# A change to a kernel

A Trainium2 kernel in Tile. Each change is traced through the code before it is run; then its result is given, and at the end why.

## The inputs

From the reference program:

~~~python
kernel_name = 'mk_seq_postln_d1_jaxref_r8_310f0e'
~~~

The reference program's inputs, by name, type and shape:

~~~text
L0_attn_x: float32 [16, 512, 128]
L0_attn_Wq: float32 [128, 128]
L0_attn_Wk: float32 [128, 128]
L0_attn_Wv: float32 [128, 128]
L0_attn_Wo: float32 [128, 128]
L0_attn_G1: float32 [128, 8]
L0_attn_G2: float32 [8, 128]
L0_attn_gamma: float32 [128]
L0_attn_beta: float32 [128]
L0_attn_theta: float32 [16, 1, 8]
L0_ffn_router_w: float32 [8, 128]
L0_ffn_rg: float32 [8, 128, 512]
L0_ffn_ru: float32 [8, 128, 512]
L0_ffn_rd: float32 [8, 512, 128]
L0_ffn_sg: float32 [128, 1024]
L0_ffn_su: float32 [128, 1024]
L0_ffn_sd: float32 [1024, 128]
~~~

## The kernel

This version passes the check below. Lines that stand in the diff are not repeated here, as marked.

~~~python
import math
from contextlib import ExitStack
import concourse.bass as bass
import concourse.tile as tile
from concourse import mybir
from concourse.bass import ds, ts
from concourse.masks import make_identity
from concourse._compat import with_exitstack
F32 = mybir.dt.float32
I32 = mybir.dt.int32
AF = mybir.ActivationFunctionType
ALU = mybir.AluOpType
AX = mybir.AxisListType
PSUM = bass.MemoryType.PSUM
DRAM = bass.MemoryType.DRAM
ORDERED = {mybir.EngineType.PE, mybir.EngineType.Activation, mybir.EngineType.DVE, mybir.EngineType.Pool}
P = 128
B, N, D = 16, 512, 128
NC = N // P
T = B * N
NT = T // P
E, CAP, IR, IS = 8, 1280, 512, 1024
NS = CAP // P
NSLOT = E * CAP
LN_EPS = 1e-5
RMS_EPS = 2.0 ** -23
FLT_MIN = 2.0 ** -126
C1 = 6.28125
C2 = 2029.0 / 2 ** 20
C3 = 2.0 * math.pi - C1 - C2
MAGIC = 1.5 * 2.0 ** 23
PI_BELOW = 3.141592
@with_exitstack
def tile_kernel(
    ctx: ExitStack,
    tc: tile.TileContext,
    x: bass.AP,
    xt: bass.AP,
    wqkv: bass.AP,
    wo: bass.AP,
    g1t: bass.AP,
    g2: bass.AP,
    gamma: bass.AP,
    beta: bass.AP,
    theta: bass.AP,
    router_t: bass.AP,
    rg: bass.AP,
    ru: bass.AP,
    rd: bass.AP,
    sg: bass.AP,
    su: bass.AP,
    sd: bass.AP,
    out: bass.AP,
):
    nc = tc.nc
    outv = out.rearrange("(t p) d -> p t d", p=P)
# ... lines 57 to 63 stand in the diff
    ident = keep.tile([P, P], F32, name="ident")
    make_identity(nc, ident)
    neghalf = keep.tile([P, NT], F32, name="neghalf")
    nc.gpsimd.memset(neghalf, -0.5)
    x1 = keep.tile([P, NT, D], F32, name="x1")
    x1T = keep.tile([P, T], F32, name="x1T")
    base = x1T.rearrange("p (t d) -> p t d", d=D)
    ms = keep.tile([P, NT], F32, name="ms")
    logits = keep.tile([P, NT, E], F32, name="logits")
    wts = keep.tile([P, 2, NT], F32, name="wts")
    idx = keep.tile([P, 2, NT], I32, name="idx")
    sg_sb = keep.tile([P, IS], F32, name="sg_sb")
    su_sb = keep.tile([P, IS], F32, name="su_sb")
    sd_sb = keep.tile([P, IS // P, D], F32, name="sd_sb")
    def ln_stats(src, mv, n):
        st = small.tile([P, n, 6], F32, tag="st", name="st")
        for c in range(n):
            nc.vector.bn_stats(st[:, c, :], src[:, c, :])
        for c in range(n):
            nc.vector.bn_aggr(mv[:, c, :], st[:, c, :])
    def rstd_of(var, n, eps):
        ve = small.tile([P, n], F32, tag="ve", name="ve")
        nc.vector.tensor_scalar(ve, var, eps, None, ALU.add)
        r = small.tile([P, n], F32, tag="rstd", name="rstd")
        nc.gpsimd.tensor_tensor(r, ve, neghalf[:, :n], ALU.pow)
# ... lines 89 to 99 stand in the diff
            sl = sp.tile([P, N], F32, tag="sl", name=f"sl_{b}_{i}")
            nc.scalar.activation(sl, pg, AF.Silu)
            h["s", i] = sl
        def up_half(i):
# ... lines 104 to 119 stand in the diff
                nc.vector.tensor_tensor(base[:, t, :], pd, x1[:, t, :], ALU.add)
        for i in range(IS // P):
            up.append(lambda i=i: gate_half(i))
            up.append(lambda i=i: up_half(i))
        for c in range(NC):
            for k in range(2):
                down.append(lambda c=c, k=k: down_half(c, k))
        return up, down
    down_of = {}
    def shared_order(seqs, psum):
        steps, behind = [], []
        for b in seqs:
            up, down = shared_steps(b, psum)
            down_of[b] = down
            steps += [(b, f) for f in up[:4]] + behind + [(b, f) for f in up[4:]]
# ... lines 135 to 148 stand in the diff
        xs, xts = {}, {}
# ... lines 150 to 164 stand in the diff
        nc.scalar.dma_start(wo_sb, wo)
        rw_sb = cst.tile([P, E], F32, name="rw_sb")
        nc.scalar.dma_start(rw_sb, router_t)
        gam = cst.tile([P, D], F32, name="gam")
        nc.scalar.dma_start(gam, gamma.partition_broadcast(P))
# ... lines 170 to 176 stand in the diff
        cst_tok = cst.tile([P, NC, 2, 16, 2, 8], F32, name="cst_tok")
# ... lines 178 to 211 stand in the diff
        )
        bmask = cst.tile([P, 64], F32, name="bmask")
        nc.gpsimd.memset(bmask, 1.0)
        nc.gpsimd.affine_select(
            bmask, bmask, pattern=[[-16, 8], [0, 8]], compare_op=ALU.is_ge, fill=0.0, base=0, channel_multiplier=1
        )
        nc.gpsimd.affine_select(
            bmask, bmask, pattern=[[16, 8], [0, 8]], compare_op=ALU.is_ge, fill=0.0, base=15, channel_multiplier=-1
        )
        rowi = cst.tile([P, 1], I32, name="rowi")
        nc.gpsimd.iota(rowi, pattern=[[0, 1]], base=0, channel_multiplier=1)
        nc.vector.tensor_scalar(rowi, rowi, 16, None, ALU.bitwise_and)
        bitf = cst.tile([P, 1], F32, name="bitf")
        nc.vector.tensor_copy(bitf, rowi)
        par = cst.tile([P, 2], F32, name="par")
        nc.vector.tensor_scalar(par[:, 0:1], bitf, -1.0 / 16, 1.0, ALU.mult, ALU.add)
        nc.vector.tensor_scalar(par[:, 1:2], bitf, 1.0 / 16, None, ALU.mult)
        expi = cst.tile([P, E], I32, name="expi")
        nc.gpsimd.iota(expi, pattern=[[1, E]], base=0, channel_multiplier=0)
        expf = cst.tile([P, E], F32, name="expf")
        nc.vector.tensor_copy(expf, expi)
        first = cst.tile([P, E], F32, name="first")
        nc.vector.tensor_scalar(first, expf, -1.0, float(E), ALU.mult, ALU.add)
        startrow = cst.tile([P, E], F32, name="startrow")
# ... lines 236 to 250 stand in the diff
            pq = ps_w.tile([P, 4, D], F32, tag="w", name=f"pq_{t}")
            nc.tensor.matmul(
                pq.rearrange("p a d -> p (a d)"), xts[b][:, ts(c, P)], W.rearrange("p a d -> p (a d)"),
                start=True, stop=True,
            )
            qk = wk2.tile([P, 2 * D], F32, tag="qk", name=f"qk_{t}")
            nc.scalar.activation(qk, pq[:, 0:2, :].rearrange("p a d -> p (a d)"), AF.Silu)
            if c == 0:
                gates[b] = wk2.tile([P, NC, D], F32, tag="gate", name=f"gate_{b}")
            nc.scalar.activation(gates[b][:, c, :], pq[:, 3, :], AF.Tanh, scale=0.5)
# ... lines 261 to 267 stand in the diff
                cst_tok[:, c].rearrange("p a h s d -> p (a h) s d"),
                ALU.mult,
            )
        def turn_over(t):
            hat = hats[t]
            pt = ps_w.tile([P, 2, 2, P], F32, tag="w", name=f"pt_{t}")
# ... lines 274 to 345 stand in the diff
            po = ps_w.tile([P, NC, D], F32, tag="w", name=f"po_{b}")
            for c in range(NC):
                nc.tensor.matmul(po[:, c, :], oT[:, ts(c, P)], wo_sb, start=True, stop=True)
            o = wk1.tile([P, NC, D], F32, tag="o", name=f"o_{b}")
            nc.vector.scalar_tensor_tensor(o, gate, 1.0, po, ALU.add, ALU.mult)
            nc.gpsimd.tensor_tensor(x_sb, x_sb, bet.unsqueeze(1).to_broadcast([P, NC, D]), ALU.add)
            yield
            mv = small.tile([P, NC, 2], F32, tag="mv", name="mv")
            ln_stats(o, mv, NC)
            r = rstd_of(mv[:, :, 1], NC, LN_EPS)
            yield
            w = wk1.tile([P, NC, D], F32, tag="w", name=f"w_{b}")
            for c in range(NC):
                nc.vector.scalar_tensor_tensor(
                    w[:, c, :], o[:, c, :], mv[:, c, 0:1], gam, ALU.subtract, ALU.mult
                )
            for c in range(NC):
                nc.vector.scalar_tensor_tensor(
                    w[:, c, :], w[:, c, :], r[:, c : c + 1], x_sb[:, c, :], ALU.mult, ALU.add
                )
            mv2 = small.tile([P, NC, 2], F32, tag="mv2", name="mv2")
            ln_stats(w, mv2, NC)
            r2 = rstd_of(mv2[:, :, 1], NC, LN_EPS)
            yield
            nb = small.tile([P, NC], F32, tag="nb", name="nb")
            nc.vector.scalar_tensor_tensor(nb, mv2[:, :, 0], -1.0, r2, ALU.mult, ALU.mult)
            nc.vector.tensor_tensor(ms[:, mine], r2, r2, ALU.mult)
            nc.vector.tensor_tensor(ms[:, mine], ms[:, mine], mv2[:, :, 1], ALU.mult)
            for c in range(NC):
                nc.scalar.activation(
                    x1[:, b * NC + c, :], w[:, c, :], AF.Identity, bias=nb[:, c : c + 1], scale=r2[:, c : c + 1]
                )
            yield
            px1 = ps_w.tile([P, N], F32, tag="w", name=f"px1_{b}")
            for c in range(NC):
                nc.tensor.transpose(px1[:, ts(c, P)], x1[:, b * NC + c, :], ident)
            nc.scalar.copy(x1T[:, ts(b, N)], px1)
            yield
            plg = ps_w.tile([P, NC, E], F32, tag="w", name=f"plg_{b}")
            for c in range(NC):
                nc.tensor.matmul(plg[:, c, :], x1T[:, ds(b * N + c * P, P)], rw_sb, start=True, stop=True)
            nc.vector.tensor_copy(logits[:, mine, :], plg)
        def route(b0, b1):
            t0, n = b0 * NC, (b1 - b0) * NC
            mine = slice(t0, t0 + n)
            def wide(name):
                return rp.tile([P, n, E], F32, tag=name, name=f"{name}_{b0}")
            def narrow(name):
                return rp.tile([P, n], F32, tag=name, name=f"{name}_{b0}")
            def by_token(t):
                return t.unsqueeze(2).to_broadcast([P, n, E])
            def by_expert(t):
# ... lines 398 to 437 stand in the diff
            self_ = sel.rearrange("p t e -> p (t e)")
# ... lines 439 to 465 stand in the diff
                out=xg_dram[:, :],
                out_offset=bass.IndirectOffsetOnAxis(ap=idx[:, k, t : t + 1], axis=0),
                in_=x1[:, t, :],
                in_offset=None,
                bounds_check=NSLOT - 1,
                oob_is_err=False,
            )
            tc.declare_no_dep(i.ins, group="scatter", reason="rows of different slots")
            tc.add_to_no_dep_group("scatter", i.ins)
        scatters = []
        def psum_a(kind):
            return ps_w, "w"
        feed = shared_order(range(NA), psum_a)
        ready = {}
        turns, todo = [], []
        def advance(gens):
# ... lines 482 to 536 stand in the diff
            rg_sb = wp.tile([P, IR], F32, tag="rg", name=f"rg_{e}")
            nc.sync.dma_start(rg_sb, rg[e])
            ru_sb = wp.tile([P, IR], F32, tag="ru", name=f"ru_{e}")
            nc.sync.dma_start(ru_sb, ru[e])
            rd_sb = wp.tile([P, IR // P, D], F32, tag="rd", name=f"rd_{e}")
            nc.sync.dma_start(rd_sb, rd[e].rearrange("(c p) d -> p c d", p=P))
            xg = wp.tile([P, NS, D], F32, tag="xg", name=f"xg_{e}")
# ... lines 544 to 550 stand in the diff
            return rg_sb, ru_sb, rd_sb, xgT
        ready = rows_of(0)
        for e in range(E):
            rg_sb, ru_sb, rd_sb, xgT = ready
            y = ep.tile([P, NS, D], F32, tag="y", name=f"y_{e}")
            for o0, n in parts:
                h = ep.tile([P, IR // P, N], F32, tag="eh", name=f"eh_{e}_{o0}")
                for i in range(IR // P):
                    pg = ps_g.tile([P, N], F32, tag="g", name=f"peg_{e}_{o0}_{i}")
                    nc.tensor.matmul(pg[:, :n], rg_sb[:, ts(i, P)], xgT[:, ds(o0, n)], start=True, stop=True)
                    pu = ps_g.tile([P, N], F32, tag="u", name=f"peu_{e}_{o0}_{i}")
                    nc.tensor.matmul(pu[:, :n], ru_sb[:, ts(i, P)], xgT[:, ds(o0, n)], start=True, stop=True)
                    sl = esp.tile([P, N], F32, tag="sl", name=f"esl_{e}_{o0}_{i}")
                    nc.scalar.activation(sl[:, :n], pg[:, :n], AF.Silu)
                    nc.vector.tensor_tensor(h[:, i, :n], sl[:, :n], pu[:, :n], ALU.mult)
                if o0 == parts[-1][0] and e + 1 < E:
                    ready = rows_of(e + 1)
                pd = ps_d.tile([P, NC, D], F32, tag="d", name=f"ped_{e}_{o0}")
                for c in range(n // P):
                    for i in range(IR // P):
                        nc.tensor.matmul(
                            pd[:, c, :], h[:, i, ts(c, P)], rd_sb[:, i, :],
                            start=(i == 0), stop=(i == IR // P - 1),
                        )
                nc.scalar.copy(y[:, o0 // P : (o0 + n) // P, :], pd[:, : n // P, :])
            nc.scalar.dma_start(y_dram[ts(e, CAP), :].rearrange("(c p) d -> p c d", p=P), y)
        pairs, stats, outs = {}, {}, {}
        def gather(t):
            pairs[t] = ys = gp.tile([P, 2, D], F32, tag="y", name=f"y_{t}")
            for k in range(2):
                nc.gpsimd.indirect_dma_start(
                    out=ys[:, k, :],
                    out_offset=None,
                    in_=y_dram[:, :],
                    in_offset=bass.IndirectOffsetOnAxis(ap=idx[:, k, t : t + 1], axis=0),
                    bounds_check=NSLOT,
                    oob_is_err=False,
                )
        def add_up(t):
            ys = pairs.pop(t)
            for k in range(2):
                nc.vector.scalar_tensor_tensor(
                    base[:, t, :], ys[:, k, :], wts[:, k, t : t + 1], base[:, t, :], ALU.mult, ALU.add
                )
            lot = lot_of[t]
            if t == lot[0]:
                stats[lot] = small.tile([P, NC, 2], F32, tag="mv", name="mv")
            ln_stats(base[:, t : t + 1, :], stats[lot][:, t - lot[0] : t - lot[0] + 1, :], 1)
        def root(lot):
            n = lot[1] - lot[0]
            outs[lot] = rstd_of(stats[lot][:, :n, 1], n, LN_EPS)
        def put_out(lot):
            n = lot[1] - lot[0]
            mv, rs = stats.pop(lot), outs.pop(lot)
            nb = small.tile([P, n], F32, tag="nb", name="nb")
            nc.vector.scalar_tensor_tensor(nb, mv[:, :n, 0], -1.0, rs, ALU.mult, ALU.mult)
            res = fp.tile([P, n, D], F32, tag="res", name=f"res_{lot[0]}")
            for c in range(n):
# ... lines 609 to 615 stand in the diff
            return (ps_d, "d") if kind == "d" else (ps_g, kind)
        with tc.manual_schedule(engines=ORDERED):
            steps = shared_order(range(NA, B), psum_c)
            downs = {b: 0 for b in range(NA, B)}
            LAG = 8
# ... lines 621 to 627 stand in the diff
                    if f in down_of[b]:
                        downs[b] += 1
                if g < NT and s >= 3 * g:
                    gather(g)
                    at[g] = s
                    g += 1
                if a < NT and a in at and s >= at[a] + LAG and (
                    a // NC < NA or downs[a // NC] >= 2 * (a % NC) + 2
                ):
                    add_up(a)
                    lot = lot_of[a]
# ... lines 639 to 650 stand in the diff
    import concourse.bacc as _bacc
    import concourse.tile as _tile
    from concourse import mybir as _mybir
    from concourse.bass_utils import run_bass_kernel_spmd as _run
    a = {k.removeprefix("L0_").removeprefix("attn_").removeprefix("ffn_"): _np.asarray(v) for k, v in inputs.items()}
    arrays = {
        "x": a["x"],
        "xt": a["x"].transpose(0, 2, 1),
        "wqkv": _np.concatenate([a["Wq"], a["Wk"], a["Wv"]], axis=1),
        "wo": a["Wo"],
        "g1t": a["G1"].T,
        "g2": a["G2"],
        "gamma": a["gamma"],
        "beta": a["beta"],
        "theta": a["theta"].reshape(128),
        "router_t": a["router_w"].T,
        "rg": a["rg"],
        "ru": a["ru"],
        "rd": a["rd"],
        "sg": a["sg"],
        "su": a["su"],
        "sd": a["sd"],
    }
    arrays = {k: _np.ascontiguousarray(v) for k, v in arrays.items()}
    nc = _bacc.Bacc("TRN2", target_bir_lowering=False, num_devices=1)
    args = [
        nc.dram_tensor(k, v.shape, _mybir.dt.from_np(v.dtype), kind="ExternalInput").ap()
        for k, v in arrays.items()
    ]
    o = nc.dram_tensor("o", (T, D), _mybir.dt.float32, kind="ExternalOutput").ap()
    with _tile.TileContext(nc) as tc:
        tile_kernel(tc, *args, o)
    r = _run(nc, [arrays], core_ids=[0])
    return r.results[0]["o"].reshape(B, N, D)
~~~

## The check

Each version is built for the chip and then run in the instruction-level simulator with its race detector on. The run must end, and the outputs must be finite and agree with the reference within bounds. A version can fail by a data race, a semaphore race, a deadlock, NaN or inf, wrong values, a read of memory that it has not written, or a refusal by the build. The simulator fills memory that was never written with NaN and refuses most reads of bytes that still belong to an earlier tile. Tile gives a tile its slot at its first write; tiles of one tag take their slots in the order in which the code first writes them, while other ready work may be reordered; a deadlock over slots is found when the kernel is built. The race detector takes semaphore waits and drains, with what follows from them, as order. Queue order serves between TensorE's matmuls and transposes, except in the row-tile case below; on another engine it does not order a compute instruction's write after an earlier compute instruction's read, whatever the distance. It also counts as data races, when nothing orders them, two engines on one PSUM bank and 32-partition quadrant, reads included; two matmuls from different row tiles of one tiling mode into one bank and quadrant; and two Pool instructions in which different Q7 cores both read or both write the same 16 partitions, the cores being counted from each operand's start partition. A wait on an engine's compute instruction covers its earlier compute instructions. Most reads of SBUF or PSUM bytes last written under another tensor's name are refused, padding included.

## Change 1, to the kernel above

~~~diff
--- before.py
+++ after.py
@@ -57,7 +57,7 @@
     keep = ctx.enter_context(tc.tile_pool(name="keep", bufs=1))
     dram = ctx.enter_context(tc.tile_pool(name="dram", bufs=1, space=DRAM))
     small = ctx.enter_context(tc.tile_pool(name="small", bufs=4))
-    hp = ctx.enter_context(tc.tile_pool(name="hid", bufs=2))
+    hp = ctx.enter_context(tc.tile_pool(name="hid", bufs=3))
     sp = ctx.enter_context(tc.tile_pool(name="sil", bufs=2))
     xg_dram = dram.tile([NSLOT, D], F32, name="xg_dram")
     y_dram = dram.tile([NSLOT + P, D], F32, name="y_dram")
@@ -89,11 +89,12 @@
         return r
     def shared_steps(b, psum):
         h = {}
+        half = IS // P // 2
         up, down = [], []
         seq = x1T[:, ts(b, N)]
         def gate_half(i):
-            if i == 0:
-                h[0] = hp.tile([P, IS // P, N], F32, tag="h", name=f"h_{b}")
+            if i % half == 0:
+                h[i // half] = hp.tile([P, half, N], F32, tag="h", name=f"h_{b}_{i}")
             pool, tag = psum("g")
             pg = pool.tile([P, N], F32, tag=tag, name=f"pg_{b}_{i}")
             nc.tensor.matmul(pg, sg_sb[:, ts(i, P)], seq, start=True, stop=True)
@@ -104,16 +105,15 @@
             pool, tag = psum("u")
             pu = pool.tile([P, N], F32, tag=tag, name=f"pu_{b}_{i}")
             nc.tensor.matmul(pu, su_sb[:, ts(i, P)], seq, start=True, stop=True)
-            nc.vector.tensor_tensor(h[0][:, i, :], h.pop(("s", i)), pu, ALU.mult)
+            nc.vector.tensor_tensor(h[i // half][:, i % half, :], h.pop(("s", i)), pu, ALU.mult)
         def down_half(c, k):
             if k == 0:
                 pool, tag = psum("d")
                 h["d"] = pool.tile([P, D], F32, tag=tag, name=f"pd_{b}_{c}")
             pd = h["d"]
-            n = IS // P // 2
-            for i in range(k * n, k * n + n):
+            for i in range(k * half, k * half + half):
                 nc.tensor.matmul(
-                    pd, h[0][:, i, ts(c, P)], sd_sb[:, i, :], start=(i == 0), stop=(i == IS // P - 1)
+                    pd, h[k][:, i - k * half, ts(c, P)], sd_sb[:, i, :], start=(i == 0), stop=(i == IS // P - 1)
                 )
             if k == 1:
                 t = b * NC + c
@@ -135,14 +135,15 @@
             behind = [(b, f) for f in down]
         return steps + behind
     NA = 7
-    groups = [(0, 4), (4, 8), (8, 11), (11, 13), (13, 15), (15, 16)]
+    groups = [(0, 3), (3, 6), (6, 9), (9, 12), (12, 14), (14, 16)]
     with ExitStack() as ph:
         cst = ph.enter_context(tc.tile_pool(name="cst", bufs=1))
         wk1 = ph.enter_context(tc.tile_pool(name="wk1", bufs=1))
         wk2 = ph.enter_context(tc.tile_pool(name="wk2", bufs=2))
-        wk3 = ph.enter_context(tc.tile_pool(name="wk3", bufs=3))
-        xp = ph.enter_context(tc.tile_pool(name="xp", bufs=4))
-        etp = ph.enter_context(tc.tile_pool(name="etp", bufs=8))
+        wk4 = ph.enter_context(tc.tile_pool(name="wk4", bufs=4))
+        wk6 = ph.enter_context(tc.tile_pool(name="wk6", bufs=6))
+        xp = ph.enter_context(tc.tile_pool(name="xp", bufs=3))
+        etp = ph.enter_context(tc.tile_pool(name="etp", bufs=4))
         rp = ph.enter_context(tc.tile_pool(name="route", bufs=1))
         ps_e = ph.enter_context(tc.tile_pool(name="ps_e", bufs=4, space=PSUM))
         ps_w = ph.enter_context(tc.tile_pool(name="ps_w", bufs=4, space=PSUM))
@@ -150,15 +151,16 @@
         def load_x(b):
             xts[b] = xT = wk2.tile([P, N], F32, tag="xT", name=f"xT_{b}")
             nc.sync.dma_start(xT, xt[b])
+        def load_x_tok(b):
             xs[b] = x_sb = xp.tile([P, NC, D], F32, tag="x_sb", name=f"x_{b}")
             nc.sync.dma_start(x_sb, x[b].rearrange("(c p) d -> p c d", p=P))
-        th_sb = cst.tile([P, D], F32, name="th_sb")
+        th_sb = wk2.tile([P, D], F32, tag="qk", name="th_sb")
         nc.sync.dma_start(th_sb, theta.partition_broadcast(P))
         W = cst.tile([P, 4, D], F32, name="W")
         nc.scalar.dma_start(W[:, 0:3, :], wqkv.rearrange("p (a d) -> p a d", d=D))
-        g1t_sb = cst.tile([8, D], F32, name="g1t_sb")
+        g1t_sb = wk2.tile([8, D], F32, tag="dm", name="g1t_sb")
         nc.scalar.dma_start(g1t_sb, g1t)
-        g2_sb = cst.tile([8, D], F32, name="g2_sb")
+        g2_sb = wk2.tile([8, D], F32, tag="dm", name="g2_sb")
         nc.scalar.dma_start(g2_sb, g2)
         load_x(0)
         wo_sb = cst.tile([P, D], F32, name="wo_sb")
@@ -170,7 +172,7 @@
         bet = cst.tile([P, D], F32, name="bet")
         nc.scalar.dma_start(bet, beta.partition_broadcast(P))
         load_x(1)
-        posi = cst.tile([P, NC], I32, name="posi")
+        posi = small.tile([P, NC], I32, tag="nb", name="posi")
         nc.gpsimd.iota(posi, pattern=[[P, NC]], base=0, channel_multiplier=1)
         pos = cst.tile([P, NC], F32, name="pos")
         nc.vector.tensor_copy(pos, posi)
@@ -178,34 +180,43 @@
         ang0 = wk1.tile([P, NC, D], F32, tag="o", name="ang0")
         for c in range(NC):
             nc.vector.tensor_scalar(ang0[:, c, :], th_sb, pos[:, c : c + 1], None, ALU.mult)
-        for s, (phase, turn) in enumerate([(math.pi / 2, 0.25), (0.0, 0.0)]):
-            k = wk2.tile([P, NC, D], F32, tag="oT", name="kturn")
-            nc.vector.tensor_scalar(k, ang0, 1.0 / (2.0 * math.pi), turn, ALU.mult, ALU.add)
-            nc.vector.tensor_scalar(k, k, MAGIC, MAGIC, ALU.add, ALU.subtract)
-            ang = wk1.tile([P, NC, D], F32, tag="w", name="ang")
-            last = ang0
-            for c in (C1, C2, C3):
-                nc.vector.scalar_tensor_tensor(ang, k, -c, last, ALU.mult, ALU.add)
-                last = ang
-            nc.vector.tensor_scalar(ang, ang, phase, -PI_BELOW, ALU.add, ALU.max)
-            nc.vector.tensor_scalar(ang, ang, PI_BELOW, None, ALU.min)
-            for c in range(NC):
-                nc.scalar.activation(
-                    cst_tok[:, c, 0, :, s, :], ang[:, c, :].rearrange("p (h d) -> p h d", d=8), AF.Sin
-                )
-        nc.vector.tensor_copy(
-            cst_tok[:, :, 1].rearrange("p c h s d -> p c (h s d)"), cst_tok[:, :, 0].rearrange("p c h s d -> p c (h s d)")
-        )
+        for c0, c1 in ((0, 1), (1, NC)):
+            for s, (phase, turn) in enumerate([(math.pi / 2, 0.25), (0.0, 0.0)]):
+                part = slice(c0, c1)
+                kf = wk2.tile([P, NC, D], F32, tag="oT", name="kturn")
+                k = kf[:, part, :]
+                nc.vector.tensor_scalar(k, ang0[:, part, :], 1.0 / (2.0 * math.pi), turn, ALU.mult, ALU.add)
+                nc.vector.tensor_scalar(k, k, MAGIC, MAGIC, ALU.add, ALU.subtract)
+                angf = wk2.tile([P, NC, D], F32, tag="gate", name="ang")
+                ang = angf[:, part, :]
+                last = ang0[:, part, :]
+                for c in (C1, C2, C3):
+                    nc.vector.scalar_tensor_tensor(ang, k, -c, last, ALU.mult, ALU.add)
+                    last = ang
+                nc.vector.tensor_scalar(ang, ang, phase, -PI_BELOW, ALU.add, ALU.max)
+                nc.vector.tensor_scalar(ang, ang, PI_BELOW, None, ALU.min)
+                for c in range(c0, c1):
+                    nc.scalar.activation(
+                        cst_tok[:, c, 0, :, s, :], angf[:, c, :].rearrange("p (h d) -> p h d", d=8), AF.Sin
+                    )
+            nc.vector.tensor_copy(
+                cst_tok[:, c0:c1, 1].rearrange("p c h s d -> p c (h s d)"),
+                cst_tok[:, c0:c1, 0].rearrange("p c h s d -> p c (h s d)"),
+            )
         pg = ps_w.tile([P, D], F32, tag="w", name="pg12")
         nc.tensor.matmul(pg, g1t_sb, g2_sb, start=True, stop=True)
         nc.vector.tensor_copy(W[:, 3, :], pg)
         nc.vector.tensor_scalar(wo_sb, wo_sb, 0.5, None, ALU.mult)
         ones = cst.tile([P, P], F32, name="ones")
         nc.vector.memset(ones, 1.0)
-        causal = cst.tile([P, P], F32, name="causal")
+        causal = wk4.tile([P, P], F32, tag="kT", name="causal")
         nc.gpsimd.affine_select(
             causal, ones, pattern=[[1, P]], compare_op=ALU.is_ge, fill=0.0, base=0, channel_multiplier=-1
         )
+        causal2 = cst.tile([P, 64], F32, name="causal2")
+        for u in range(2):
+            part = slice(64 * u, 64 * u + 64)
+            nc.vector.tensor_copy(causal2[part, :], causal[part, part])
         tri = cst.tile([P, P], F32, name="tri")
         nc.gpsimd.affine_select(
             tri, ones, pattern=[[1, P]], compare_op=ALU.is_gt, fill=0.0, base=0, channel_multiplier=-1
@@ -236,15 +247,13 @@
         nc.vector.tensor_scalar(startrow, expf, float(CAP), float(-NSLOT), ALU.mult, ALU.add)
         count = cst.tile([P, E], F32, name="count")
         nc.vector.memset(count, 0.0)
-        NVP = 4
+        NVP = 6
         vpads = []
         for i in range(NVP):
             vp = cst.tile([P, 4, 4, 40], F32, name=f"vpad{i}")
             nc.gpsimd.memset(vp, 0.0)
             vpads.append(vp)
-        zer = cst.tile([P, D], F32, name="zer")
-        nc.vector.memset(zer, 0.0)
-        nc.sync.dma_start(y_dram[ds(NSLOT, P), :], zer)
+        nc.sync.dma_start(y_dram[ds(NSLOT, P), :], vpads[-1].rearrange("p a b d -> p (a b d)")[:, :D])
         hats, qkt, ets, states, gates, oTs = {}, {}, {}, {}, {}, {}
         def project(t):
             b, c = divmod(t, NC)
@@ -261,7 +270,7 @@
             nc.scalar.copy(
                 vpads[t % NVP][:, :, :, 0:8], pq[:, 2, :].rearrange("p (a b d) -> p a b d", a=4, b=4)
             )
-            hats[t] = hat = wk2.tile([P, 2, 2 * D], F32, tag="hat", name=f"hat_{t}")
+            hats[t] = hat = wk4.tile([P, 2, 2 * D], F32, tag="hat", name=f"hat_{t}")
             nc.vector.tensor_tensor(
                 hat.rearrange("p a (h s d) -> p (a h) s d", s=2, d=8),
                 qk.rearrange("p (h d) -> p h d", d=8).unsqueeze(2).to_broadcast([P, 32, 2, 8]),
@@ -274,72 +283,115 @@
             for a in range(2):
                 for s in range(2):
                     nc.tensor.transpose(pt[:, a, s, :], hat[:, a, ts(s, P)], ident)
-            kT = wk2.tile([P, 2, P], F32, tag="kT", name=f"kT_{t}")
+            kT = wk4.tile([P, 2, P], F32, tag="kT", name=f"kT_{t}")
             nc.scalar.copy(kT, pt[:, 1])
-            q2 = wk2.tile([P, 2, 2, P], F32, tag="q2", name=f"q2_{t}")
+            q2 = wk4.tile([P, 2, 2, P], F32, tag="q2", name=f"q2_{t}")
             for j in range(2):
                 nc.scalar.activation(q2[:, :, j, :], pt[:, 0], AF.Copy, scale=par[:, j : j + 1])
-            qT = wk3.tile([P, 2, P], F32, tag="qT", name=f"qT_{t}")
+            qT = wk6.tile([P, 2, P], F32, tag="qT", name=f"qT_{t}")
             nc.scalar.copy(qT, pt[:, 0])
             qkt[t] = (kT, q2, qT)
-        def remember(t):
-            b, c = divmod(t, NC)
-            hat = hats.pop(t)
-            if c + 1 == NC:
-                return
-            vp = vpads[t % NVP]
-            pst = ps_w.tile([P, 2, 64], F32, tag="w", name=f"pst_{t}")
-            for s in range(2):
-                nc.tensor.matmul(
-                    pst[:, s, :], hat[:, 1, ts(s, P)], vp[:, 2 * s : 2 * s + 2, :, 0:8], start=True, stop=True
-                )
-            states[t] = new = wk3.tile([P, 2, 64], F32, tag="state", name=f"state_{t}")
-            mask = bmask.unsqueeze(1).to_broadcast([P, 2, 64])
-            if c == 0:
-                nc.vector.tensor_tensor(new, pst, mask, ALU.mult)
-            else:
-                add = wk2.tile([P, 2, 64], F32, tag="add", name=f"add_{t}")
-                nc.vector.tensor_tensor(add, pst, mask, ALU.mult)
-                nc.gpsimd.tensor_tensor(new, states[t - 1], add, ALU.add)
-        def energies(t):
-            kT, q2, _ = qkt[t]
-            pes = [ps_e.tile([P, 4, P], F32, tag="e", name=f"pe_{t}_{g}") for g in range(4)]
-            for s in range(2):
-                for g in range(4):
-                    rows = slice(32 * g, 32 * g + 32)
-                    nc.tensor.matmul(
-                        pes[g][:, 2 * s : 2 * s + 2, :], kT[rows, s, :], q2[rows, s, :, :], start=True, stop=True
-                    )
-            ets[t] = []
+        def remember(p):
+            first_pair = 2 * p % NC == 0
+            hx = [hats.pop(2 * p + x) for x in range(2)]
+            vx = [vpads[(2 * p + x) % NVP] for x in range(2)]
+            psts = [ps_w.tile([P, 2, 2, 64], F32, tag="w", name=f"pst_{p}_{u}") for u in range(2)]
+            for x in range(2):
+                last = not first_pair and x == 1
+                for s in range(2):
+                    for i in range(4):
+                        for u in range(1 if last else 2):
+                            rows = slice(64 * u, 64 * u + 64)
+                            nc.tensor.matmul(
+                                psts[u][32 * i : 32 * i + 32, x, s, :],
+                                hx[x][rows, 1, ds(s * P + 32 * i, 32)],
+                                vx[x][rows, 2 * s : 2 * s + 2, :, 0:8],
+                                start=True, stop=True,
+                            )
+            dm = wk2.tile([P, 2, 2, 2, 64], F32, tag="dm", name=f"dm_{p}")
+            for u in range(2):
+                n = 2 if first_pair or u == 0 else 1
+                nc.vector.tensor_tensor(
+                    dm[:, u, :n].rearrange("p x s v -> p (x s) v"),
+                    psts[u][:, :n].rearrange("p x s v -> p (x s) v"),
+                    bmask.unsqueeze(1).to_broadcast([P, 2 * n, 64]),
+                    ALU.mult,
+                )
+            st = wk2.tile([P, 4, 2, 64], F32, tag="state", name=f"state_{p}")
+            at = None if first_pair else states[p - 1][3]
+            states[p] = []
+            for x in range(2):
+                for u in range(2):
+                    if not first_pair and x == 1 and u == 1:
+                        break
+                    if at is None:
+                        at = dm[:, u, x]
+                    else:
+                        new = st[:, 2 * x + u]
+                        nc.gpsimd.tensor_tensor(new, at, dm[:, u, x], ALU.add)
+                        at = new
+                    states[p].append(at)
+        def energies(p):
+            pes = [ps_e.tile([P, 2, 4, 64], F32, tag="e", name=f"pe_{p}_{g}") for g in range(4)]
+            for x in range(2):
+                kT, q2, _ = qkt[2 * p + x]
+                for s in range(2):
+                    for g in range(4):
+                        rows = slice(32 * g, 32 * g + 32)
+                        for u in range(2):
+                            mine = slice(64 * u, 64 * u + 64)
+                            nc.tensor.matmul(
+                                pes[g][mine, x, 2 * s : 2 * s + 2, :], kT[rows, s, mine], q2[rows, s, :, mine],
+                                start=True, stop=True,
+                            )
+            ets[p] = []
             for g in range(4):
-                et = etp.tile([P, 4, P], F32, tag="et", name=f"et_{t}_{g}")
-                nc.vector.tensor_tensor(et, pes[g], causal.unsqueeze(1).to_broadcast([P, 4, P]), ALU.mult)
-                ets[t].append(et)
-        def values(t):
-            b, c = divmod(t, NC)
-            et, vpf = ets.pop(t), vpads[t % NVP].rearrange("p a b d -> p (a b d)")
-            _, _, qT = qkt.pop(t)
-            pout = ps_w.tile([P, P], F32, tag="w", name=f"pout_{t}")
-            if c > 0:
-                state = states.pop(t - 1) if c == NC - 1 else states[t - 1]
-                for a in (0, 2, 1, 3):
-                    s = a // 2
-                    nc.tensor.matmul(
-                        pout[32 * a : 32 * a + 32, :], state[:, s, ts(a % 2, 32)], qT[:, s, :],
-                        start=True, stop=False,
-                    )
-            for gg in range(2):
-                for j in range(2):
+                et = etp.tile([P, 2, 4, 64], F32, tag="et", name=f"et_{p}_{g}")
+                nc.vector.tensor_tensor(
+                    et.rearrange("p x h n -> p (x h) n"), pes[g].rearrange("p x h n -> p (x h) n"),
+                    causal2.unsqueeze(1).to_broadcast([P, 8, 64]), ALU.mult,
+                )
+                ets[p].append(et)
+        def values(p):
+            b, half = divmod(p, 2)
+            et = ets.pop(p)
+            vx = [vpads[(2 * p + x) % NVP].rearrange("p a b d -> p (a b d)") for x in range(2)]
+            qx = [qkt.pop(2 * p + x)[2] for x in range(2)]
+            begun = set()
+            def begin(u, a):
+                new = (u, a) not in begun
+                begun.add((u, a))
+                return new
+            pouts = [ps_w.tile([P, 2, 64], F32, tag="w", name=f"pout_{p}_{u}") for u in range(2)]
+            for x in range(2):
+                for u in range(2):
+                    if half == 0 and x == 0 and u == 0:
+                        continue
+                    i = 2 * x + u - 1
+                    state = states[p][i] if i >= 0 else states[p - 1][3]
                     for a in (0, 2, 1, 3):
-                        s, g = a // 2, 2 * (a % 2) + gg
-                        at = a * 160 + 32 * (2 * gg + j)
                         nc.tensor.matmul(
-                            pout[32 * a : 32 * a + 32, :], vpf[:, at : at + 32], et[g][:, 2 * s + j, :],
-                            start=(c == 0 and gg == 0 and j == 0), stop=(gg == 1 and j == 1),
+                            pouts[u][32 * a : 32 * a + 32, x, :], state[:, a // 2, ts(a % 2, 32)],
+                            qx[x][:, a // 2, ds(64 * u, 64)], start=begin(u, a), stop=False,
                         )
-            if c == 0:
+            for x in range(2):
+                for gg in range(2):
+                    for j in range(2):
+                        for a in (0, 2, 1, 3):
+                            s, g = a // 2, 2 * (a % 2) + gg
+                            at = a * 160 + 32 * (2 * gg + j)
+                            for u in range(2):
+                                rows = slice(64 * u, 64 * u + 64)
+                                nc.tensor.matmul(
+                                    pouts[u][32 * a : 32 * a + 32, x, :],
+                                    vx[x][rows, at : at + 32], et[g][rows, x, 2 * s + j, :],
+                                    start=begin(u, a), stop=(x == 1 and gg == 1 and j == 1),
+                                )
+            if half == 0:
                 oTs[b] = wk2.tile([P, N], F32, tag="oT", name=f"oT_{b}")
-            nc.scalar.copy(oTs[b][:, ts(c, P)], pout)
+            oT = oTs[b][:, ts(half, 2 * P)].rearrange("p (x u n) -> p x u n", x=2, u=2)
+            for u in range(2):
+                nc.scalar.copy(oT[:, :, u, :], pouts[u])
         def after(b):
             mine = slice(b * NC, b * NC + NC)
             oT, gate, x_sb = oTs.pop(b), gates.pop(b), xs.pop(b)
@@ -398,40 +450,57 @@
                 return t.unsqueeze(1).to_broadcast([P, n, E])
             rms = narrow("rms")
             nc.vector.tensor_scalar(rms, ms[:, mine], RMS_EPS, None, ALU.add)
+            yield
             nc.gpsimd.tensor_tensor(rms, rms, neghalf[:, :n], ALU.pow)
             yield
             prob = wide("prob")
             nc.vector.tensor_tensor(prob, logits[:, mine, :], by_token(rms), ALU.mult)
+            yield
             top = narrow("top")
             nc.vector.tensor_reduce(top, prob, AX.X, ALU.max)
+            yield
             nc.vector.tensor_tensor(prob, prob, by_token(top), ALU.subtract)
+            yield
             nc.scalar.activation(prob, prob, AF.Exp)
             yield
             tot = narrow("tot")
             nc.vector.tensor_reduce(tot, prob, AX.X, ALU.add)
+            yield
             nc.vector.reciprocal(tot, tot)
+            yield
             nc.vector.tensor_tensor(prob, prob, by_token(tot), ALU.mult)
+            yield
             nc.vector.scalar_tensor_tensor(prob, prob, FLT_MIN, prob, ALU.is_ge, ALU.mult)
+            yield
             hots, tops = [], []
             tmp = wide("tmp")
             for k in range(2):
                 m = narrow(f"m{k}")
                 nc.vector.tensor_reduce(m, prob, AX.X, ALU.max)
+                yield
                 nc.vector.tensor_tensor(tmp, prob, by_token(m), ALU.is_equal)
+                yield
                 nc.vector.tensor_tensor(tmp, tmp, by_expert(first), ALU.mult)
+                yield
                 f = narrow(f"f{k}")
                 nc.vector.tensor_reduce(f, tmp, AX.X, ALU.max)
+                yield
                 hot = wide(f"hot{k}")
                 nc.vector.tensor_tensor(hot, tmp, by_token(f), ALU.is_equal)
+                yield
                 if k == 0:
                     nc.vector.scalar_tensor_tensor(prob, hot, -4.0, prob, ALU.mult, ALU.add)
+                    yield
                 hots.append(hot)
                 tops.append(m)
             both = narrow("both")
             nc.vector.tensor_tensor(both, tops[0], tops[1], ALU.add)
+            yield
             nc.vector.reciprocal(both, both)
+            yield
             for k in range(2):
                 nc.vector.tensor_tensor(wts[:, k, mine], tops[k], both, ALU.mult)
+                yield
             sel = wide("sel")
             nc.vector.tensor_tensor(sel, hots[0], hots[1], ALU.add)
             yield
@@ -439,27 +508,40 @@
             pin = ps_w.tile([P, 2, n, E], F32, tag="w", name=f"pin_{b0}")
             nc.tensor.matmul(pin[:, 0].rearrange("p t e -> p (t e)"), tri, self_, start=True, stop=True)
             nc.tensor.matmul(pin[:, 1].rearrange("p t e -> p (t e)"), ones, self_, start=True, stop=True)
+            inside = rp.tile([P, 2, n, E], F32, tag="inside", name=f"inside_{b0}")
+            nc.scalar.copy(inside, pin)
             sums = [rp.tile([P, n + 1, E], F32, tag=f"sum{i}", name=f"sum{i}_{b0}") for i in range(2)]
             nc.vector.tensor_copy(sums[0][:, 0, :], count)
-            nc.vector.tensor_copy(sums[0][:, 1:, :], pin[:, 1])
+            yield
+            nc.vector.tensor_copy(sums[0][:, 1:, :], inside[:, 1])
+            yield
             step, a = 1, 0
             while step <= n:
                 s0, s1 = sums[a], sums[1 - a]
                 nc.vector.tensor_tensor(s1[:, step:, :], s0[:, step:, :], s0[:, : n + 1 - step, :], ALU.add)
+                yield
                 nc.vector.tensor_copy(s1[:, :step, :], s0[:, :step, :])
+                yield
                 step, a = 2 * step, 1 - a
             nc.vector.tensor_copy(count, sums[a][:, n, :])
+            yield
             rank = sums[a][:, :n, :]
-            nc.vector.tensor_tensor(rank, rank, pin[:, 0], ALU.add)
+            nc.vector.tensor_tensor(rank, rank, inside[:, 0], ALU.add)
+            yield
             nc.vector.tensor_scalar(tmp, rank, float(CAP), None, ALU.is_lt)
+            yield
             nc.vector.tensor_tensor(rank, rank, by_expert(startrow), ALU.add)
+            yield
             nc.vector.tensor_tensor(rank, rank, tmp, ALU.mult)
+            yield
             for k in range(2):
                 nc.vector.tensor_tensor(tmp, rank, hots[k], ALU.mult)
+                yield
                 f = narrow(f"slot{k}")
                 nc.vector.tensor_reduce(f, tmp, AX.X, ALU.add)
+                yield
                 nc.vector.tensor_scalar(idx[:, k, mine], f, float(NSLOT), None, ALU.add)
-            yield
+                yield
             scatters.extend((k, t) for t in range(t0, t0 + n) for k in range(2))
         def scatter(k, t):
             i = nc.gpsimd.indirect_dma_start(
@@ -482,55 +564,71 @@
             for g in list(gens):
                 if next(g, gens) is gens:
                     gens.remove(g)
-        def shared(t, n):
+        def shared(p, n=1):
             for _ in range(n):
-                if feed and ready.get(feed[0][0], 10 ** 9) <= t:
+                if feed and ready.get(feed[0][0], 10 ** 9) <= p:
                     feed.pop(0)[1]()
+        def sprinkle(p, n):
+            for _ in range(n):
+                if todo and todo[0][0] <= p and next(todo[0][1], todo) is todo:
+                    todo.pop(0)
+            if scatters:
+                scatter(*scatters.pop(0))
+        NPAIR = NT // 2
         with tc.manual_schedule(engines=ORDERED):
-            t = -2
-            while t < NT + 1 or turns or todo or feed or scatters:
-                per = 1 if t <= NT else 2
-                if 0 <= t + 2 < NT:
-                    if (t + 2) % NC == 0 and 2 <= (t + 2) // NC + 1 < B:
-                        load_x((t + 2) // NC + 1)
-                    project(t + 2)
-                if t == 4:
+            p = -1
+            while p <= NPAIR or turns or todo or feed or scatters:
+                here, coming = 0 <= p < NPAIR, p + 1 < NPAIR
+                n = 5 if p <= NPAIR else 9
+                if coming:
+                    b, half = divmod(p + 1, 2)
+                    if half == 0 and 1 <= b < B - 1:
+                        load_x(b + 1)
+                    if half == 1:
+                        load_x_tok(b)
+                    project(2 * p + 2)
+                if p == 2:
                     nc.sync.dma_start(sg_sb, sg)
                     nc.sync.dma_start(su_sb, su)
                     nc.sync.dma_start(sd_sb, sd.rearrange("(c p) d -> p c d", p=P))
-                shared(t, per)
-                if 0 <= t + 1 < NT:
-                    turn_over(t + 1)
-                shared(t, per)
+                shared(p)
+                sprinkle(p, n)
+                if coming:
+                    project(2 * p + 3)
+                shared(p)
+                sprinkle(p, n)
+                if coming:
+                    turn_over(2 * p + 2)
+                shared(p)
+                sprinkle(p, n)
+                if coming:
+                    turn_over(2 * p + 3)
+                shared(p)
+                sprinkle(p, n)
                 advance(turns)
-                if 0 <= t + 1 < NT:
-                    remember(t + 1)
-                if 0 <= t < NT:
-                    energies(t)
-                if 0 <= t - 1 < NT:
-                    values(t - 1)
-                if 0 <= t - 1 < NT and (t - 1) % NC == NC - 1:
-                    b = (t - 1) // NC
+                if 0 <= p - 1 < NPAIR:
+                    values(p - 1)
+                sprinkle(p, n)
+                if here:
+                    remember(p)
+                    energies(p)
+                if 0 <= p - 1 < NPAIR and (p - 1) % 2 == 1:
+                    b = (p - 1) // 2
                     turns.append(after(b))
-                    ready[b] = t + 6
+                    ready[b] = p + 3
                     for b0, b1 in groups:
                         if b == b1 - 1:
-                            todo.append([t + 7, route(b0, b1)])
-                for item in list(todo):
-                    if t >= item[0] and item is todo[0] and next(item[1], todo) is todo:
-                        todo.remove(item)
-                for _ in range(3):
-                    if scatters:
-                        scatter(*scatters.pop(0))
-                t += 1
+                            todo.append([p + 4, route(b0, b1)])
+                advance(turns)
+                sprinkle(p, n)
+                p += 1
     with ExitStack() as ph:
         wp = ph.enter_context(tc.tile_pool(name="wexp", bufs=2))
         ep = ph.enter_context(tc.tile_pool(name="eio", bufs=2))
         esp = ph.enter_context(tc.tile_pool(name="esil", bufs=3))
         gp = ph.enter_context(tc.tile_pool(name="gath", bufs=12))
         fp = ph.enter_context(tc.tile_pool(name="fin", bufs=3))
-        ps_t = ph.enter_context(tc.tile_pool(name="ps_t", bufs=2, space=PSUM))
-        ps_g = ph.enter_context(tc.tile_pool(name="ps_g", bufs=2, space=PSUM))
+        ps_g = ph.enter_context(tc.tile_pool(name="ps_g", bufs=3, space=PSUM))
         ps_d = ph.enter_context(tc.tile_pool(name="ps_d", bufs=2, space=PSUM))
         parts = [(0, 512), (512, 512), (1024, 256)]
         def rows_of(e):
@@ -544,7 +642,7 @@
             nc.sync.dma_start(xg, xg_dram[ts(e, CAP), :].rearrange("(c p) d -> p c d", p=P))
             xgT = ep.tile([P, CAP], F32, tag="xgT", name=f"xgT_{e}")
             for o0, n in parts:
-                pt = ps_t.tile([P, N], F32, tag="t", name=f"ept_{e}_{o0}")
+                pt = ps_d.tile([P, N], F32, tag="d", name=f"ept_{e}_{o0}")
                 for c in range(n // P):
                     nc.tensor.transpose(pt[:, ts(c, P)], xg[:, o0 // P + c, :], ident)
                 nc.vector.tensor_copy(xgT[:, ds(o0, n)], pt[:, :n])
@@ -609,7 +707,9 @@
                 nc.scalar.activation(
                     res[:, c, :], base[:, lot[0] + c, :], AF.Identity, bias=nb[:, c : c + 1], scale=rs[:, c : c + 1]
                 )
-            nc.sync.dma_start(outv[:, lot[0] : lot[1], :], res)
+                if c == n - 1:
+                    nc.sync.dma_start(outv[:, lot[0] : lot[1], :], res)
+                yield
         lots = [(b * NC, b * NC + NC) for b in range(B - 1)] + [(t, t + 1) for t in range(NT - NC, NT)]
         lot_of = {t: lot for lot in lots for t in range(*lot)}
         def psum_c(kind):
@@ -621,7 +721,8 @@
             plan = {}
             g, a, s = 0, 0, 0
             at = {}
-            while s < len(steps) or a < NT or plan:
+            leaving = []
+            while s < len(steps) or a < NT or plan or leaving:
                 if s < len(steps):
                     b, f = steps[s]
                     f()
@@ -639,12 +740,15 @@
                     if a == lot[1] - 1:
                         wait = 3 if s < len(steps) else 0
                         plan.setdefault(s + wait, []).append(lambda lot=lot: root(lot))
-                        plan.setdefault(s + 2 * wait, []).append(lambda lot=lot: put_out(lot))
+                        plan.setdefault(s + 2 * wait, []).append(lambda lot=lot: leaving.append(put_out(lot)))
                     a += 1
                 for k in sorted(plan):
                     if k <= s:
                         for f in plan.pop(k):
                             f()
+                for _ in range(1 if s < len(steps) else NC):
+                    if leaving and next(leaving[0], plan) is plan:
+                        leaving.pop(0)
                 s += 1
 def kernel(**inputs):
     import numpy as _np
~~~

### Trace

1. Hunks in order.
 - `hp` goes to 3 buffers. Tag `h` is split into `[P, half, N]` halves.
 - `groups` are resized. `wk3` goes; `wk4` and `wk6` arrive; `xp` is 3 and `etp` is 4.
 - `load_x_tok` is split off. `th_sb`, `g1t_sb`, `g2_sb`, `posi` and `causal` borrow rotating tags.
 - The angle tables are built in two parts. `causal2` is new, `NVP` is 6, and `zer` gives way to a `vpads[-1]` view.
 - `remember`, `energies` and `values` work on pairs of 128-token blocks, in 64-row chunks.
 - `route` gains yields and `inside`. The main loop goes by pair `p`.
 - `ps_t` goes and `ps_g` has 3 buffers. `put_out` becomes a generator.

2. Hidden halves. `half` is 4. The order is `up[:4]` of b, the downs of b-1, then `up[4:]` of b. During `up[:4]`, h0 and h1 of b-1 and h0 of b are live: 3 of 3 slots. Is h1 of b written before a slot frees? Its first write is in `up_half(4)`, after the downs of b-1. `down_half(c, k)` reads `h[k][:, i - k*half]`, so i=4 gives index 0. The slots fit.

3. Borrowed tags. `th_sb` is read only for `ang0`, before any `qk_0`. `g1t_sb` and `g2_sb` take the two `dm` slots, and the `pg12` matmul reads them before `dm_0`. `causal` is read by the `causal2` copies, before `kT_0`. `angf[:, c, :]` is read only for c in `range(c0, c1)`, the part just written. The DMA to `y_dram[ds(NSLOT, P), :]` reads `vpads[-1]` after its memset, and `project(5)` writes it later under a tracked dependency. Every byte is written before its read.

4. Live ranges by pair. Iteration p runs `project(2p+2)` and `(2p+3)`, both turn-overs, `values(p-1)`, `remember(p)`, `energies(p)`.
 - hat: 2p..2p+3 is 4 of 4. kT and q2: 4 of 4.
 - qT: `values(p-1)` still needs 2p-2 and 2p-1, so 6 of 6. vpads: the same 6, mod `NVP`.
 - et: `values(p-1)` precedes `energies(p)`, so 4 of 4.
 - xT for b+1 is loaded at p=2b-1; xT of b-1 was last used at p=2b-2.
 - x_sb of b lives from iteration 2b to 2b+3, at most 2 of 3.
 - gate of b+2 arrives at 2b+3; gate of b is read at 2b+2.
 
 No slot is asked for before its last reader in program order.

5. `remember`. `psts[u]` takes only row tile `rows = 64u..64u+63`, and each u has its own PSUM tile, hence its own bank. Could row tiles meet in one bank? `psts[u]` fixes u. In the second pair, x=1, u=1 is not computed; is it read? n is 1 for u=1 there, and the sum loop breaks at that point. In the first pair `states[p][0]` is a `dm` view, and `st[:, 0]` is neither written nor read. The second pair has 3 entries and `values` asks for i up to 2. `dm` and `state` have 2 slots each: `values(p-1)` reads `states[p-2][3]` before `remember(p)` overwrites that slot. This closes.

6. `energies`. `pes[g]` is 2*4*64 = 512 fp32, one bank, and row tile g alone writes it, at column halves 64u. kT partitions are 32g..32g+31 on both operands. Each block is a single `start=True` matmul, and cleared bits of neighbouring columns lose nothing since none accumulates. The `causal2` row 64+r holds `causal[64+r, 64+c]`, so the mask is right for both chunks.

7. `values` accumulation. Does one `start=True` per (u, a) serve both x columns? The Trainium skill's PSUM page states that the flag clears the whole bank on the quadrants written, and a later matmul without it overwrites where the bit is clear. For half 0, u=0, the first is the x=1 state matmul; x=0 values then find clear bits and overwrite, while x=1 values add. For u=1, the x=0 state starts the bank, and the x=1 state finds clear bits. M is 32, exactly one quadrant a. Every element gets the right sum.

8. Row tiles in `pouts[u]`. State matmuls take all 128 rows; value matmuls take 64 rows at 64u. Among 64-row matmuls a bank sees only one u. The full-row ones are another tiling mode, and the check names different row tiles of one mode. ACT copies `pouts[u]` after all of them. This closes on the stated rule.

9. PSUM slots on `ps_w`. `psts` needs 2, `pouts` 2, and a shared `pd` can stay open between steps: at most 3 of 4 at once, since each other tile is read in the same block as its matmul. Later banks: `ps_g` 3*2 + `ps_d` 2 = 8. `ept` in `ps_d` is copied out before `ped` is taken.

10. Route. n is 12 or 8. Scan steps 1, 2, 4, 8 cover 13 rows. `pin` is emptied into `inside` with no yield between, so it holds no slot across yields. Only `todo[0]` advances, so single-buffer tags are used by one group at a time. Group start at 2b+6 follows the `logits` write, chunk 6 of `after`, at 2b+5. `ready[b]` is 2b+5, after x1T at 2b+4.

11. `put_out`. Can delayed reads exhaust four `mv` slots? There are 9*24 = 216 steps. The last downs are 208..215, so tokens 60..63 add at 209, 211, 213, 215. Lot 56..59 leaves from 201. Four `mv` are live at 215, all that exist, and no fifth follows. `leaving[0]` runs alone, so `res` needs one slot. The loop condition includes `leaving`, so all leave.

12. SBUF in bytes per partition:
 - keep 81920, hid 24576, sil 4096, small 1024 (32-byte padding): 111616.
 - cst 28992, with vpads 15360 and cst_tok 8192: 140608.
 - wk1 4096, wk2 22528, wk4 20480, wk6 6144: 193856.
 - xp 6144, etp 8192: 208192.
 - route: 1920 + 768 + 832 + 640 = 4160: 212352.
 
 The SBUF page gives 224 - 16, about 208 KiB. It fits by about 500 bytes, a margin that groups of 12 token blocks provide.

13. Forecast: no fault is found. The riskiest access is the shared-bank accumulation in `values`, closed by `start=begin(u, a)` with one bank per u. The narrow space sum and the mix of full-row and 64-row matmuls leave some doubt. A pass is expected.

Verdict before the run: it passes the check (chance of passing: 79 in 100).

### Result

The version passed the check. It also gave the right result on a Trainium2 chip.

## Why change 1 passed

A near version deadlocked:

~~~text
DeadlockException: Deadlock detected!
Tile x_3_1526 (needed by I-1527, InstDMACopy from kernel.py::156) is waiting for a slot of tag 'x_sb' of pool 'xp' (bufs=3); all of that tag's slots are held by x_0_284, x_1_612, x_2_1049.
Tile xT_4_1291 (needed by I-1292, InstDMACopy from kernel.py::153) is waiting for a slot of tag 'xT' of pool 'wk2' (bufs=2); all of that tag's slots are held by xT_2_411, xT_3_826.
Tile gate_2_832 (needed by I-833, InstActivation from kernel.py::269) is waiting for a slot of tag 'gate' of pool 'wk2' (bufs=2); all of that tag's slots are held by gate_0_247, gate_1_417.
[cut]
~~~

From that version to this one (the hunks that bear on the fault; 3 others are left out):

~~~diff
--- before.py
+++ after.py
@@ -594,5 +598,4 @@
                 shared(p)
                 sprinkle(p, n)
-                advance(turns)
                 if coming:
                     turn_over(2 * p + 2)
@@ -610,12 +613,13 @@
                     remember(p)
                     energies(p)
-                sprinkle(p, n)
                 if 0 <= p - 1 < NPAIR and (p - 1) % 2 == 1:
                     b = (p - 1) // 2
                     turns.append(after(b))
-                    ready[b] = p + 4
+                    ready[b] = p + 3
                     for b0, b1 in groups:
                         if b == b1 - 1:
                             todo.append([p + 4, route(b0, b1)])
+                advance(turns)
+                sprinkle(p, n)
                 p += 1
     with ExitStack() as ph:
~~~

The place most easily broken is the two-slot `gate` tag. `project(2 * p + 2)` first writes the gate of sequence b+2 at p = 2b+3. The gate of b is read last by `scalar_tensor_tensor(o, gate, 1.0, po, ...)`, in the first segment of `after(b)`. That generator is appended at p = 2b+2, and the `advance(turns)` after the append runs the segment in that iteration, before the next `project`.

The near version lacked that call. Its first `advance(turns)` after the append came at p = 2b+3, behind both `project` calls. The message shows it: `gate_2_832` waits while `gate_0_247` and `gate_1_417` hold both slots. The likely cycle is this. ScalarE stands at the gate write. The read of gate 0 on VectorE stands behind the `hat` product of the second `project`, which needs a `qk` that ScalarE issues after the gate. `manual_schedule` fixes both orders. The waits of `x_3` and `xT_4` are likely consequences.

The rule comes from the check's account of slots and the message. A `start=True` on every state matmul would clear another x column's bits in one bank, by the PSUM page; not run. `begin(u, a)` avoids that.

The trace in hindsight. The forecast was right. Step 4 decided it: "gate of b+2 arrives at 2b+3; gate of b is read at 2b+2" recounts correctly, though it does not quote the `advance(turns)` after the append that makes it so. The space sum recounts to 212352 bytes, about 500 under the limit of about 208 KiB, and the 216 steps and four live `mv` tiles hold too. Step 13 named the accumulation in `values` as riskiest; the near version's reported failure was the gate slot. The result settles the space doubt, and the mix of full-row and 64-row matmuls passed both the check and the chip run.

To carry over. When a software-pipelined loop with fixed engine order is regrouped, check for each rotating tag that the call issuing a tile's last read stands before the call that first writes the tile reusing its slot. With generators, for a read in the first segment, count from the append to the first advance after it.
